# A change to a kernel

A Trainium2 kernel in raw Bass. Each change is traced through the code before it is run; then its result is given, and at the end why.

## The reference

~~~python
import numpy as np
import jax
import jax.numpy as jnp
def _softmax(x, axis=-1):
    return jax.nn.softmax(x, axis=axis)
def _gelu(x):
    return jax.nn.gelu(x, approximate=True)
def _silu(x):
    return jax.nn.silu(x)
def _sigmoid(x):
    return jax.nn.sigmoid(x)
def _layernorm(x, axis=-1, eps=1e-05):
    m = jnp.mean(x, axis=axis, keepdims=True)
    v = jnp.var(x, axis=axis, keepdims=True)
    return (x - m) / jnp.sqrt(v + eps)
def _scatter_add(tgt, idx, src, axis=0):
    return tgt.at[idx].add(src)
def _segment_sum(src, seg, n):
    return jax.ops.segment_sum(src, seg, n)
kernel_name = 'mk_adj_preln_d1_adj_r2_325dd4'
def setup_inputs(seed: int=0):
    np.random.seed(seed)
    _w = jnp.asarray
    def _rec_inputs():
        import jax
        import jax.numpy as jnp
        _gk = jax.random.key(seed)
        x = -7.135e-05 + 1 * jax.random.normal(jax.random.fold_in(_gk, 1), (128, 120, 512), jnp.float32)
        _a = jax.random.bernoulli(jax.random.fold_in(_gk, 2), 0.0666667, (120, 120))
        _a = jnp.logical_or(_a, jnp.swapaxes(_a, -1, -2))
        _af = _a.astype(jnp.float32)
        _d = jnp.maximum(_af.sum(-1), 1.0) ** (-0.5)
        _af = _af * _d[..., :, None] * _d[..., None, :]
        adj = _af
        return (x, adj)
    x, adj = _rec_inputs()
    def _L0_gnn_setup():
        import jax, jax.numpy as jnp
        import numpy as np
        B, N, D_IN, HID, D_OUT = (64, 120, 512, 128, 512)
        BN_EPS = 1e-05
        def _pw_conv(x, w, b):
            return jnp.einsum('bcl,oc->bol', x, w) + b[None, :, None]
        def _maxpool2(x):
            Bx, C, L = x.shape
            return x.reshape(Bx, C, L // 2, 2).max(axis=-1)
        key = jax.random.key(seed)
        ks = jax.random.split(key, 12)
        feats = jax.random.normal(ks[0], (B, N, D_IN), jnp.float32)
        R = jax.random.uniform(ks[1], (N, N), jnp.float32)
        A = 0.5 * (R + R.T) * (1.0 - jnp.eye(N, dtype=jnp.float32))
        s = lambda fan: 1.0 / np.sqrt(fan)
        return {'features': feats, 'A': A, 'W1': jax.random.normal(ks[2], (D_IN, HID), jnp.float32) * s(D_IN), 'b1': jnp.zeros((HID,), jnp.float32), 'W2': jax.random.normal(ks[3], (HID, D_OUT), jnp.float32) * s(HID), 'b2': jnp.zeros((D_OUT,), jnp.float32), 'g_w': jax.random.normal(ks[4], (HID, N), jnp.float32) * s(N), 'g_b': jnp.zeros((HID,), jnp.float32), 'th_w': jax.random.normal(ks[5], (HID, N), jnp.float32) * s(N), 'th_b': jnp.zeros((HID,), jnp.float32), 'ph_w': jax.random.normal(ks[6], (HID, N), jnp.float32) * s(N), 'ph_b': jnp.zeros((HID,), jnp.float32), 'wo_w': jax.random.normal(ks[7], (N, HID), jnp.float32) * s(HID), 'wo_b': jnp.zeros((N,), jnp.float32), 'bn_gamma': jax.random.normal(ks[8], (N,), jnp.float32), 'bn_beta': jnp.zeros((N,), jnp.float32), 'bn_mean': jnp.zeros((N,), jnp.float32), 'bn_var': jnp.ones((N,), jnp.float32)}
    _L0_gnn_all = _L0_gnn_setup()
    _L0_gnn_in = {k: v for k, v in _L0_gnn_all.items() if k in ('W1', 'b1', 'W2', 'b2', 'g_w', 'g_b', 'th_w', 'th_b', 'ph_w', 'ph_b', 'wo_w', 'wo_b', 'bn_gamma', 'bn_beta', 'bn_mean', 'bn_var')}
    del _L0_gnn_all
    return {'x': x, 'adj': adj, 'L0_gnn_W1': _L0_gnn_in['W1'], 'L0_gnn_b1': _L0_gnn_in['b1'], 'L0_gnn_W2': _L0_gnn_in['W2'], 'L0_gnn_b2': _L0_gnn_in['b2'], 'L0_gnn_g_w': _L0_gnn_in['g_w'], 'L0_gnn_g_b': _L0_gnn_in['g_b'], 'L0_gnn_th_w': _L0_gnn_in['th_w'], 'L0_gnn_th_b': _L0_gnn_in['th_b'], 'L0_gnn_ph_w': _L0_gnn_in['ph_w'], 'L0_gnn_ph_b': _L0_gnn_in['ph_b'], 'L0_gnn_wo_w': _L0_gnn_in['wo_w'], 'L0_gnn_wo_b': _L0_gnn_in['wo_b'], 'L0_gnn_bn_gamma': _L0_gnn_in['bn_gamma'], 'L0_gnn_bn_beta': _L0_gnn_in['bn_beta'], 'L0_gnn_bn_mean': _L0_gnn_in['bn_mean'], 'L0_gnn_bn_var': _L0_gnn_in['bn_var']}
def reference(x, adj, L0_gnn_W1, L0_gnn_b1, L0_gnn_W2, L0_gnn_b2, L0_gnn_g_w, L0_gnn_g_b, L0_gnn_th_w, L0_gnn_th_b, L0_gnn_ph_w, L0_gnn_ph_b, L0_gnn_wo_w, L0_gnn_wo_b, L0_gnn_bn_gamma, L0_gnn_bn_beta, L0_gnn_bn_mean, L0_gnn_bn_var):
    import jax
    import jax.numpy as jnp
    def _L0_gnn_ref(features, A, W1, b1, W2, b2, g_w, g_b, th_w, th_b, ph_w, ph_b, wo_w, wo_b, bn_gamma, bn_beta, bn_mean, bn_var):
        import jax, jax.numpy as jnp
        import numpy as np
        B, N, D_IN, HID, D_OUT = (64, 120, 512, 128, 512)
        BN_EPS = 1e-05
        def _pw_conv(x, w, b):
            return jnp.einsum('bcl,oc->bol', x, w) + b[None, :, None]
        def _maxpool2(x):
            Bx, C, L = x.shape
            return x.reshape(Bx, C, L // 2, 2).max(axis=-1)
        degv = A.sum(axis=0) + A.sum(axis=1) - jnp.diagonal(A)
        dinv = jax.lax.stop_gradient(degv ** (-0.5))
        Lap = jnp.diag(degv) - A
        Ln = dinv[:, None] * Lap * dinv[None, :]
        _, U = jnp.linalg.eigh(Ln)
        agg = jnp.einsum('vn,bvd->bnd', U, features)
        h = jax.nn.relu(agg @ W1 + b1)
        out = h @ W2 + b2
        x = out
        g_x = _maxpool2(_pw_conv(x, g_w, g_b)).transpose(0, 2, 1)
        theta_x = _pw_conv(x, th_w, th_b).transpose(0, 2, 1)
        phi_x = _maxpool2(_pw_conv(x, ph_w, ph_b))
        f = jnp.einsum('blc,bcm->blm', theta_x, phi_x)
        f_div_C = jax.nn.softmax(f, axis=-1)
        y = jnp.einsum('blm,bmc->blc', f_div_C, g_x).transpose(0, 2, 1)
        w_y = _pw_conv(y, wo_w, wo_b)
        inv_std = (bn_var + BN_EPS) ** (-0.5)
        w_y = (w_y - bn_mean[None, :, None]) * (inv_std * bn_gamma)[None, :, None] + bn_beta[None, :, None]
        z = w_y + x
        return jnp.einsum('nv,bvd->bnd', U, z) + z
    h = jnp.maximum(_layernorm(x, axis=-1), 0.0)
    x = x + _L0_gnn_ref(h, adj, L0_gnn_W1, L0_gnn_b1, L0_gnn_W2, L0_gnn_b2, L0_gnn_g_w, L0_gnn_g_b, L0_gnn_th_w, L0_gnn_th_b, L0_gnn_ph_w, L0_gnn_ph_b, L0_gnn_wo_w, L0_gnn_wo_b, L0_gnn_bn_gamma, L0_gnn_bn_beta, L0_gnn_bn_mean, L0_gnn_bn_var)
    return x
_drawn_inputs = setup_inputs
def setup_inputs(seed=0):
    import zlib
    import numpy as np
    out = dict(_drawn_inputs(seed))
    spreads = {'L0_gnn_b1': (0.0, 0.1),
     'L0_gnn_b2': (0.0, 0.1),
     'L0_gnn_g_b': (0.0, 0.1),
     'L0_gnn_th_b': (0.0, 0.1),
     'L0_gnn_ph_b': (0.0, 0.1),
     'L0_gnn_wo_b': (0.0, 0.1),
     'L0_gnn_bn_beta': (0.0, 0.1),
     'L0_gnn_bn_mean': (0.0, 0.1),
     'L0_gnn_bn_var': (1.0, 0.2)}
    factors = {}
    for name, (base, spread) in spreads.items():
        noise = np.random.default_rng([zlib.crc32(name.encode()), seed]).standard_normal(out[name].shape)
        drawn = base * np.exp(spread * noise) if base else spread * noise
        out[name] = jnp.asarray(drawn.astype(out[name].dtype))
    for name, factor in factors.items():
        out[name] = (out[name] * factor).astype(out[name].dtype)
    return out
~~~

## The kernel

This version passes the check below. Parts that the changes do not touch are left out, as marked.

~~~python
from contextlib import ExitStack
import numpy as np
import concourse.bass as bass
from concourse import mybir
from concourse.alu_op_type import AluOpType as ALU
F32, F32R = mybir.dt.float32, mybir.dt.float32r
ACT = mybir.ActivationFunctionType
AX = mybir.AxisListType.X
P = 128
N, D, HID, BATCH = 120, 512, 128, 128
N1 = N + 1
DC = D // P
HALF = D // 2
STEPS = N - 2
LEAF = 15
ROT = LEAF - 1
SWEEPS = 48
KS = 8
ROUNDS = 8
EPS = 2.0 ** -24
LN_EPS = 1e-5
BN_EPS = 1e-5
# ... lines 23 to 38 left out
    at, col, arrays = {}, 0, []
    for name, v in parts.items():
        at[name] = (col, col + v.shape[1])
# ... lines 42 to 45 left out
    def __init__(self, engine, sem):
        self.engine, self.sem, self.n = engine, sem, 0
    def mark(self, ins):
        self.n += 1
        ins.then_inc(self.sem, 1)
    def wait(self, back=0):
        if self.n > back:
            self.engine.wait_ge(self.sem, self.n - back)
    def link(self, ins):
        self.mark(ins)
        self.wait()
    def reset(self):
        self.wait()
        self.engine.sem_clear(self.sem)
        self.n = 0
def gnn_block(nc, x, adj, W1, b1, W2, b2, g_w, g_b, th_w, th_b, ph_w, ph_b, wo_w, wo_b,
              bn_gamma, bn_beta, bn_mean, bn_var, consts, out, dbg=None):
    _, at = shape_constants()
    with ExitStack() as ctx:
        def sb(name, *shape):
            return ctx.enter_context(nc.sbuf_tensor(name, list(shape), F32))
        def sbr(name, *shape):
            return ctx.enter_context(nc.sbuf_tensor(name, list(shape), F32R))
        def sem(name):
            return ctx.enter_context(nc.semaphore(name))
        bank = [ctx.enter_context(nc.psum_tensor(f"bank{i}", [P, 512], F32)) for i in range(8)]
        C = sb("C", P, consts.shape[1])
        def const(name):
            return C[:, at[name][0]:at[name][1]]
# ... lines 75 to 77 left out
        w1_sb = sb("w1_sb", P, DC, HID)
# ... lines 79 to 96 left out
        LQ = sb("LQ", P, 2 * N)
        M = sb("M", P, N + 2 + 2 * N)
        XC, EC, MI = slice(0, 1), slice(1, 2), slice(2, N + 2)
        MA, MQ = slice(N + 2, 2 * N + 2), slice(2 * N + 2, 3 * N + 2)
# ... lines 101 to 106 left out
        T = sb("T", P, 2 * N + 1)
        TD = sb("TD", P, 2 * N)
        QT = sb("QT", P, N)
        LT = sb("LT", P, 2 * LEAF + 1)
# ... lines 111 to 122 left out
        U = sb("U", P, N)
# ... lines 124 to 128 left out
        Y = sb("Y", P, BATCH * HID)
# ... lines 130 to 223 left out
        WEIGHTS = 18
        POOL0 = 4
        QC = slice(P, P + N)
        block = ctx.enter_context(nc.Block())
        def column(v, n):
            return v.rearrange("(n o) -> n o", o=1)
        @block.sync
        def _(sp):
# ... lines 232 to 239 left out
            sp.dma_start(wo_sb[0:N, :], wo_w).then_inc(s_w, 16)
            sp.dma_start(w1_sb[:, :, :], W1.rearrange("(c p) h -> p c h", p=P)).then_inc(s_w, 16)
            sp.dma_start(w2_sb[:, :], W2).then_inc(s_w, 16)
            sp.dma_start(b2_row[:, :], b2.rearrange("(o d) -> o d", o=1)).then_inc(s_w, 16)
            def load_ln(b, par, free):
                if free:
                    sp.wait_ge(s_yrelu, b - 1)
                    sp.wait_ge(s_ysq, b - 1)
                sp.dma_start(xin[0:N, par, :], x[bass.ds(b, 1), :, :].rearrange("o n d -> (o n) d")).then_inc(s_xl[par], 16)
# ... lines 249 to 253 left out
            def load_res(b, par, free):
                if free:
                    sp.wait_ge(s_res, b - 1)
                sp.dma_start(xres[0:N, par, :], x[bass.ds(b, 1), :, :].rearrange("o n d -> (o n) d")).then_inc(s_xr[par], 16)
            def store(b, par):
                sp.wait_ge(s_res, b + 1)
                sp.dma_start(out[bass.ds(b, 1), :, :].rearrange("o n d -> (o n) d"), res[0:N, par, :]).then_inc(s_st[par], 16)
# ... lines 261 to 275 left out
        def _(dve):
            ch = Chain(dve, s_v)
            TS, TT, STT = dve.tensor_scalar, dve.tensor_tensor, dve.scalar_tensor_tensor
            def dot(acc, a, b, op0=ALU.mult, op1=ALU.add, init=0.0):
                n = a.shape[-1]
                return dve.tensor_tensor_reduce(junk[0:1, 0:n], a, b, 1.0, init, op0, op1, acc)
            def absolute(to, a):
                return STT(out=to, in0=a, scalar=-1.0, in1=a, op0=ALU.mult, op1=ALU.max)
            def upper(to, a):
                return dve.tensor_copy(to, a)
            def lower(to, a, up):
                return TT(to, a, up.bitcast(F32), ALU.subtract)
# ... lines 288 to 292 left out
            A = A0[0:N, :]
# ... lines 294 to 370 left out
            def bisect(n, a, e, an, first_round=False):
# ... lines 372 to 416 left out
                if first_round:
# ... lines 418 to 422 left out
                    TT(Qs[:, :, :].rearrange("p i k -> p (i k)").rearrange("p (k j) -> p k j", k=KS),
                       cnt[:, :].unsqueeze(2).broadcast_to([P, KS, N]),
                       index.unsqueeze(1).broadcast_to([P, KS, N]), ALU.is_le).then_inc(s_ind, 1)
                    dve.wait_ge(s_cs, 1)
                    ch.link(TT(t1[0:N], bank[3][0:N, 0:1], wk[0:N], ALU.mult))
# ... lines 428 to 430 left out
                with dve.Fori(0, rounds) as r:
# ... lines 432 to 434 left out
                    ch.link(TS(cnt[:, :], cnt[:, :], row_no, None, ALU.is_le))
                    ch.link(dve.tensor_reduce(t1, cnt[:, :], AX, ALU.add))
                    ch.link(TT(t1, t1, wk, ALU.mult))
                    ch.mark(TT(lo, lo, t1, ALU.add))
# ... lines 439 to 442 left out
            def twisted(n, a, e, an):
                al, up, dn, ru, rd, z = (ev[:, i, 0:n] for i in range(6))
                ch.mark(TS(al, a, lam, None, ALU.subtract))
                ch.wait()
                ch.mark(dve.tensor_copy(dn[:, 0:1], al[:, 0:1]))
                ch.mark(dve.tensor_copy(up[:, n - 1:n], al[:, n - 1:n]))
                for i in range(1, n):
                    j = n - 1 - i
                    ch.wait(back=1)
                    ch.mark(dve.reciprocal(rd[:, i - 1:i], dn[:, i - 1:i]))
                    ch.wait(back=1)
                    ch.mark(dve.reciprocal(ru[:, j + 1:j + 2], up[:, j + 1:j + 2]))
                    ch.wait(back=1)
                    ch.mark(STT(out=dn[:, i:i + 1], in0=rd[:, i - 1:i], scalar=nE2[:, i:i + 1],
# ... lines 457 to 461 left out
                gam, oh2 = ev[:, 6, 0:n], ev[:, 7, 0:n]
                ch.mark(dve.reciprocal(rd[:, n - 1:n], dn[:, n - 1:n]))
                ch.mark(dve.reciprocal(ru[:, 0:1], up[:, 0:1]))
                ch.link(TT(gam, dn, up, ALU.add))
                ch.link(TT(gam, gam, al, ALU.subtract))
                ch.link(absolute(gam, gam))
                ch.link(dve.tensor_reduce(t0, gam, AX, ALU.min))
                ch.link(TS(oh2, gam, t0, None, ALU.is_le))
                ch.link(dve.tensor_tensor_scan(ev[:, 6, 1:n + 1], oh2, oh2, 0.0, ALU.max, ALU.max))
                ch.mark(dve.memset(ev[:, 6, 0:1], 0.0))
                ch.wait()
# ... lines 473 to 483 left out
                ch.link(TT(z, dn, up, ALU.add))
                ch.link(TT(z, z, oh2, ALU.subtract))
                ch.link(TT(al, z, z, ALU.mult))
                ch.link(dve.tensor_reduce(t0, al, AX, ALU.add))
            La, Le, Ln_ = LT[:, 0:LEAF], LT[:, LEAF:2 * LEAF], LT[:, LEAF + 1:2 * LEAF + 1]
            ch.mark(dve.memset(LT[:, :], 0.0))
            ch.mark(dve.memset(lf[:, :], 0.0))
            ch.wait()
            ch.mark(dve.tensor_copy(LT[:, 0:2 * LEAF].rearrange("p (g i) -> p g i", g=2),
                                    T[:, 0:2 * N].rearrange("p (g i) -> p g i", g=2)[:, :, 0:LEAF]))
            ch.mark(TS(t0, T[:, N + LEAF:N + LEAF + 1], -1.0, None, ALU.mult))
            ch.wait()
            ch.link(TT(t0, t0, T[:, N + LEAF:N + LEAF + 1], ALU.min))
            ch.link(TT(La[:, LEAF - 1:LEAF], La[:, LEAF - 1:LEAF], t0, ALU.add))
            bisect(LEAF, La, Le, Ln_)
            twisted(LEAF, La, Le, Ln_)
            ch.mark(dve.tensor_copy(lv[:, 0:1], lam))
            ch.link(dve.reciprocal(t1, t0))
            ch.mark(TS(lv[:, 1:2], ev[:, 0, 0:1], t1, None, ALU.mult))
            TS(lv[:, 2:3], ev[:, 0, LEAF - 1:LEAF], t1, None, ALU.mult).then_inc(s_setv, 1)
            LAM, W, L, oh, o, ohm, c, cL, q, Ln, Wn, Lk, Wk, keep, c2, rc, X1, X2, y, cs, csd, MSK, km = (
                lf[:, 16 * i:16 * i + LEAF] for i in range(23))
            assert 16 * 23 <= 400
            (Lmax, S, SW, rS, rSW, base, A1, dp, e2u, t3, rE, e2, d_l, d_m, dd, dlt, sd, sqd, root, den,
             rden, ns, f_, aa, nf, rem, act_, WG, fl, Gs, Gd, sgnS, lmin, fac, nz, bneg, nneg, Ls) = (
                lf[:, 400 + i:401 + i] for i in range(38))
            dve.wait_ge(s_tb, 2)
            ch.mark(dve.tensor_copy(lf[:, 0:48].rearrange("o (g i) -> o g i", g=3)[:, :, 0:LEAF],
                                    bank[3][0:1, 0:48].rearrange("o (g i) -> o g i", g=3)[:, :, 0:LEAF]))
            ch.mark(dve.memset(sgnS, 1.0))
            ch.mark(dve.memset(act_, 1.0))
            ch.mark(dve.memset(rem, float(LEAF)))
            ch.mark(dve.memset(MSK, 1.0))
            ch.wait()
            ch.link(dve.tensor_reduce(lmin, LAM, AX, ALU.min))
            ch.mark(TS(LAM, LAM, lmin, None, ALU.subtract))
            def dot2(to, acc, a, b, init=0.0):
                return dve.tensor_tensor_reduce(to, a, b, 1.0, init, ALU.mult, ALU.add, acc)
            ch.reset()
            with dve.Fori(0, SWEEPS // 3) as t:
                for s in (3 * t, 3 * t + 1, 3 * t + 2):
                    ch.wait()
                    ch.mark(dve.tensor_reduce(Lmax, L, AX, ALU.max))
                    ch.mark(dve.tensor_reduce(S, L, AX, ALU.add))
                    ch.wait(back=1)
                    ch.mark(STT(out=oh, in0=L, scalar=Lmax, in1=LAM, op0=ALU.is_ge, op1=ALU.mult))
                    ch.mark(dve.tensor_reduce(SW, W, AX, ALU.add))
                    ch.wait(back=1)
                    ch.mark(dve.tensor_reduce(base, oh, AX, ALU.max))
                    ch.mark(dve.reciprocal(rS, S))
                    ch.wait(back=1)
                    ch.mark(TT(o, LAM, base.broadcast_to([1, LEAF]), ALU.subtract))
                    ch.mark(TS(ohm, LAM, base, -1.0, ALU.is_equal, ALU.mult))
                    ch.wait(back=1)
                    ch.mark(dot(A1, o, L))
                    ch.mark(dve.reciprocal(rSW, SW))
                    ch.wait(back=1)
                    ch.mark(TT(dp, A1, rS, ALU.mult))
                    ch.mark(TT(Ln, L, rS.broadcast_to([1, LEAF]), ALU.mult))
                    ch.wait(back=1)
                    ch.mark(TT(c, o, dp.broadcast_to([1, LEAF]), ALU.subtract))
                    ch.mark(TT(Wn, W, rSW.broadcast_to([1, LEAF]), ALU.mult))
                    ch.wait(back=1)
                    ch.mark(TT(cL, c, Ln, ALU.mult))
                    ch.mark(STT(out=d_l, in0=dp, scalar=base, in1=lmin, op0=ALU.add, op1=ALU.add))
                    ch.wait(back=1)
                    ch.link(dot2(q, e2, cL, c, init=1e-30))
                    ch.mark(dve.tensor_tensor_reduce(X2, q, c, 1.0, 0.0, ALU.mult, ALU.add, t3))
                    ch.mark(dve.reciprocal(rE, e2))
                    ch.wait()
                    ch.link(STT(out=dlt, in0=t3, scalar=0.5, in1=rE, op0=ALU.mult, op1=ALU.mult))
                    STT(out=sqd, in0=dlt, scalar=dlt, in1=e2, op0=ALU.mult, op1=ALU.add).then_inc(s_lw, 1)
                    ch.mark(TS(sd, dlt, 0.0, 2.0, ALU.is_ge, ALU.mult))
                    ch.mark(STT(out=d_m, in0=dlt, scalar=2.0, in1=d_l, op0=ALU.mult, op1=ALU.add))
                    ch.wait(back=1)
                    ch.mark(TS(sd, sd, -1.0, None, ALU.add))
                    ch.wait(back=1)
                    ch.link(STT(out=dd, in0=d_m, scalar=EPS * EPS, in1=d_l, op0=ALU.mult, op1=ALU.mult))
                    dve.wait_ge(s_lr, s + 1)
                    ch.mark(STT(out=den, in0=root, scalar=sd, in1=dlt, op0=ALU.mult, op1=ALU.add))
                    ch.mark(absolute(dd, dd))
                    ch.wait(back=1)
                    ch.mark(dve.reciprocal(rden, den))
                    ch.wait(back=1)
                    ch.mark(STT(out=f_, in0=dd, scalar=e2, in1=act_, op0=ALU.is_ge, op1=ALU.mult))
                    ch.wait(back=1)
                    ch.mark(STT(out=ns, in0=rden, scalar=e2, in1=dp, op0=ALU.mult, op1=ALU.subtract))
                    ch.wait(back=1)
                    ch.mark(TT(aa, act_, f_, ALU.subtract))
                    ch.wait(back=1)
                    ch.mark(TS(c2, o, ns, 1e-8, ALU.add, ALU.add))
                    ch.mark(TS(nf, f_, -1.0, 1.0, ALU.mult, ALU.add))
                    ch.wait(back=1)
                    ch.mark(dve.reciprocal(rc, c2))
                    ch.mark(TS(keep, ohm, f_, 1.0, ALU.mult, ALU.add))
                    ch.mark(TT(y, c2, c2, ALU.mult))
                    ch.mark(STT(out=X1, in0=c, scalar=f_, in1=c, op0=ALU.mult, op1=ALU.mult))
                    ch.wait(back=3)
                    ch.mark(STT(out=X2, in0=rc, scalar=nf, in1=rc, op0=ALU.mult, op1=ALU.mult))
                    ch.wait(back=3)
                    ch.mark(TT(Lk, Ln, keep, ALU.mult))
                    ch.mark(dot2(csd, WG, c2, Wn))
                    ch.wait(back=2)
                    ch.mark(TT(X2, X2, X1, ALU.add))
                    ch.mark(TT(Wk, Wn, keep, ALU.mult))
                    ch.mark(TS(y, y, -1.0, aa, ALU.add, ALU.mult))
                    ch.wait(back=2)
                    ch.mark(TT(L, Lk, X2, ALU.mult))
                    ch.mark(TT(MSK, MSK, keep, ALU.mult))
                    ch.wait(back=2)
                    ch.mark(STT(out=W, in0=y, scalar=1.0, in1=Wk, op0=ALU.add, op1=ALU.mult))
                    ch.mark(TS(fl, WG, 0.0, -2.0, ALU.is_gt, ALU.mult))
                    ch.mark(TT(csd, c2, cs, ALU.subtract))
                    ch.mark(TT(Gd, WG, Gs, ALU.subtract))
                    ch.wait(back=2)
                    ch.mark(TS(fl, fl, aa, 1.0, ALU.mult, ALU.add))
                    ch.mark(TT(rem, rem, f_, ALU.subtract))
                    ch.wait(back=2)
                    ch.mark(STT(out=cs, in0=csd, scalar=aa, in1=cs, op0=ALU.mult, op1=ALU.add))
                    ch.mark(STT(out=Gs, in0=Gd, scalar=aa, in1=Gs, op0=ALU.mult, op1=ALU.add))
                    ch.wait(back=2)
                    ch.mark(TS(act_, rem, 2.5, None, ALU.is_gt))
                    ch.mark(TT(sgnS, sgnS, fl, ALU.mult))
                ch.reset()
            ch.wait()
            ch.link(TT(Wk, W, MSK, ALU.mult))
            ch.mark(dve.tensor_reduce(SW, Wk, AX, ALU.add))
            ch.mark(dve.tensor_reduce(Lmax, Wk, AX, ALU.max))
            ch.wait()
            ch.mark(dve.reciprocal(rSW, SW))
            ch.mark(STT(out=oh, in0=Wk, scalar=Lmax, in1=LAM, op0=ALU.is_ge, op1=ALU.mult))
            ch.mark(dot2(q, Ls, LAM, MSK))
            ch.wait()
            ch.link(dve.tensor_reduce(base, oh, AX, ALU.max))
            ch.link(TS(o, LAM, base, None, ALU.subtract))
            ch.link(dot(A1, o, Wk))
            ch.link(TS(dp, A1, rSW, None, ALU.mult))
            ch.mark(TS(c, o, dp, None, ALU.subtract))
            ch.mark(TS(d_l, dp, base, None, ALU.add))
            ch.wait()
            ch.mark(TT(cL, c, Wk, ALU.mult))
            ch.mark(TT(d_m, Ls, d_l, ALU.subtract))
            ch.wait()
            ch.link(dot2(q, e2u, cL, c))
            ch.mark(TS(e2, e2u, rSW, None, ALU.mult))
            ch.mark(TT(bneg, d_l, d_m, ALU.is_ge))
            ch.mark(TS(d_m, d_m, lmin, None, ALU.add))
            ch.link(TS(d_l, d_l, lmin, None, ALU.add))
            ch.link(STT(out=dd, in0=d_m, scalar=EPS * EPS, in1=d_l, op0=ALU.mult, op1=ALU.mult))
            ch.link(absolute(dd, dd))
            ch.mark(TT(nz, e2, dd, ALU.is_gt))
            ch.link(TS(cs, cs, 0.0, None, ALU.is_lt))
            ch.link(dot2(q, nneg, cs, MSK))
            ch.link(TS(nneg, nneg, -1.0, None, ALU.add))
            ch.link(TT(nneg, nneg, nneg, ALU.mult))
            ch.link(TS(nneg, nneg, -0.5, Gs, ALU.add, ALU.mult))
            ch.link(TS(fac, nneg, 0.0, 2.0, ALU.is_ge, ALU.mult))
            ch.link(TS(fac, fac, bneg, -1.0, ALU.mult, ALU.add))
            ch.link(TS(fac, fac, -1.0, None, ALU.add))
# ... lines 643 to 649 left out
            dve.wait_ge(s_setv, 8)
            ch.mark(dve.tensor_reduce(sgn[:, 0:8], al.rearrange("p (c i) -> p c i", i=LEAF), AX, ALU.add))
            ch.wait()
            ch.link(dve.tensor_tensor_scan(sgn[:, 8:16], sgn[:, 0:8], sgn[:, 0:8], 0.0, ALU.add, ALU.bypass))
            zc = z.rearrange("p (c i) -> p c i", i=LEAF)
            ac = a.rearrange("p (c i) -> p c i", i=LEAF)
            ec = e.rearrange("p (c i) -> p c i", i=LEAF)
            eN = an.rearrange("p (c i) -> p c i", i=LEAF)
            inA, E, zA, zB, c_, aE7, dA, dB, ndef, sg7, rz, thr = (sgn[:, 16 + 7 * i:23 + 7 * i] for i in range(12))
            ch.mark(TS(inA, sgn[:, 8:15], half, None, ALU.is_gt))
            ch.link(dve.tensor_copy(E, ec[:, 1:8, 0]))
            ch.mark(absolute(aE7, E))
            ch.link(TS(c_, E, 0.0, 2.0, ALU.is_ge, ALU.mult))
            ch.link(TS(c_, c_, -1.0, None, ALU.add))
            ch.link(TT(c_, c_, zc[:, 1:8, 0], ALU.mult))
            ch.link(TT(c_, c_, zc[:, 0:7, LEAF - 1], ALU.add))
            ch.mark(TT(zA, ec[:, 0:7, LEAF - 1], zc[:, 0:7, LEAF - 2], ALU.mult))
            ch.mark(TT(zB, eN[:, 1:8, 0], zc[:, 1:8, 1], ALU.mult))
            ch.mark(TT(dA, ac[:, 0:7, LEAF - 1], aE7, ALU.subtract))
            ch.mark(TT(dB, ac[:, 1:8, 0], aE7, ALU.subtract))
            ch.wait()
            ch.mark(TS(dA, dA, lam, None, ALU.subtract))
            ch.mark(TS(dB, dB, lam, None, ALU.subtract))
            ch.wait()
            ch.mark(dve.reciprocal(dA, dA))
            ch.mark(dve.reciprocal(dB, dB))
            ch.wait()
            ch.mark(TT(zA, zA, dA, ALU.mult))
            ch.mark(TT(zB, zB, dB, ALU.mult))
            ch.wait()
            ch.link(TT(zA, zA, zB, ALU.subtract))
            ch.link(TT(zA, zA, inA, ALU.mult))
            ch.link(TT(zA, zA, zB, ALU.add))
            ch.mark(absolute(zA, zA))
            ch.mark(absolute(zB, c_))
            ch.wait()
            ch.link(TT(zA, zA, zB, ALU.max))
            dve.wait_ge(s_setup, 2)
            ch.mark(dve.reciprocal(rz[:, 0:1], bi[:, 7:8]))
            ch.link(TT(zA, zA, aE7, ALU.mult))
            ch.link(TS(zA, zA, rz[:, 0:1], 2.0 ** 0.5, ALU.mult, ALU.mult))
# ... lines 691 to 693 left out
            ch.mark(TS(ndef, zA, thr[:, 0:1], None, ALU.is_gt))
            ch.link(TS(sg7, c_, 0.0, -2.0, ALU.is_ge, ALU.mult))
            ch.link(TS(sg7, sg7, 1.0, None, ALU.add))
            reach, nA, d1, nD = (sgn[:, 100 + 0:107], zA, zB, dA)
# ... lines 698 to 730 left out
            ch.link(TS(ve, var_, BN_EPS, None, ALU.add))
            TS(t8, wob_, mean_, None, ALU.subtract).then_inc(s_setv, 1)
            dve.wait_ge(s_setv, 11)
            dve.wait_ge(s_setup, 3)
# ... lines 735 to 756 left out
            def keep_out(b, par):
                dve.wait_ge(s_omm, b + 1)
                if not isinstance(b, int) or b >= 1:
                    dve.wait_ge(s_ol, b)
                TT(outA[0:N, :], bank[1][0:N, :], b2_all[0:N, :], ALU.add).then_inc(s_o, 1)
                if not isinstance(b, int) or b >= 2:
                    dve.wait_ge(s_fa, b - 1)
                dve.wait_ge(s_o, b + 1)
                upper(outH[0:N1, par, :], outA[0:N1, :]).then_inc(s_oh, 1)
            def lower_h(b, par):
                dve.wait_ge(s_h, b + 1)
                lower(hTL[:, par, :], hT[:, par, :], hTH[:, par, :]).then_inc(s_hl, 1)
            def lower_psi_g(b, par):
                dve.wait_ge(s_ps, b + 1)
                lower(psiL[0:N1, par, :], bank[2][0:N1, 0:HALF], psiH[0:N1, par, :]).then_inc(s_psl, 1)
                dve.wait_ge(s_gt, b + 1)
                lower(gTL[:, par, :, :], bank[3][:, 0:2 * N].rearrange("p (m n) -> p m n", m=2),
                      gTH[:, par, :, :]).then_inc(s_gtl, 1)
            def pool_phi(b, par):
                dve.wait_ge(s_phmm, b + 1)
                if not isinstance(b, int) or b >= 2:
                    dve.wait_ge(s_gtmm, b - 1)
                dve.tensor_reduce(phP[:, par, :], bank[2][:, :].rearrange("p (m t) -> p m t", t=2),
                                  AX, ALU.max).then_inc(s_ph, 1)
            def pool_g(b, par):
                dve.wait_ge(s_gmm, b + 1)
                dve.tensor_reduce(gP[:, par, :], bank[3][:, :].rearrange("p (m t) -> p m t", t=2),
                                  AX, ALU.max).then_inc(s_g, 1)
            def scores_max(b, par):
                dve.wait_ge(s_fmm, b + 1)
                for h in range(2):
                    dve.tensor_reduce(nmax[:, par, 2 * h:2 * h + 2],
                                      bank[4 + h][:, :].rearrange("p (c m) -> p c m", c=2),
                                      AX, ALU.max, negate=True).then_inc(s_mx, 1)
            def sums(b, par):
                dve.wait_ge(s_exp, DC * (b + 1))
                dve.reciprocal(rsum[:, par, :], ssum[:, par, :]).then_inc(s_rs, 1)
            def lower_probs(b, par):
                for m in range(2):
                    dve.wait_ge(s_pt, 2 * b + m + 1)
                    lower(prL[:, m, :], bank[6 + m][:, :], prH[:, m, :]).then_inc(s_ptl, 1)
            def residual(b, par):
                dve.wait_ge(s_fin, b + 1)
                dve.wait_ge(s_xr[par], 8 * (b + 2 - par))
                if not isinstance(b, int) or b >= 2:
                    dve.wait_ge(s_st[par], 8 * (b - par))
                TT(res[0:N, par, :], bank[0][0:N, :], xres[0:N, par, :], ALU.add).then_inc(s_res, 1)
# ... lines 804 to 833 left out
            def row_sum(b, par):
                act.wait_ge(s_xl[par], 8 * (b + 2 - par))
                if not isinstance(b, int) or b >= 1:
                    act.wait_ge(s_ysq, b)
                act.activation(scr[0:N, :], xin[0:N, par, :], ACT.Copy,
                               accum_out=st[0:N, par, 0:1]).then_inc(s_ysum, 1)
            def relu_squares(b, par):
                act.wait_ge(s_ymean, b + 1)
                if not isinstance(b, int) or b >= 2:
                    act.wait_ge(s_ytr, b - 1)
                act.activation(rl[0:N, par, :], xin[0:N, par, :], ACT.Relu,
                               bias=st[0:N, par, 1:2]).then_inc(s_yrelu, 1)
                act.wait_ge(s_ysum, b + 1)
                if not isinstance(b, int) or b >= 2:
                    act.wait_ge(s_pool, b + POOL0 - 1)
                act.activation(scr[0:N, :], xin[0:N, par, :], ACT.Square, bias=st[0:N, par, 1:2],
                               accum_out=st[0:N, par, 2:3]).then_inc(s_ysq, 1)
            def keep_relu_t(b, par):
                act.wait_ge(s_ytr, b + 1)
                if not isinstance(b, int) or b >= 2:
                    act.wait_ge(s_ymm, b - 1)
                act.activation(rlT[:, par, :, :], bank[7][:, 0:DC * N].rearrange("p (c n) -> p c n", c=DC),
                               ACT.Copy).then_inc(s_yev, 1)
            def keep_first(b, par):
                act.wait_ge(s_ymm, b + 1)
                act.wait_ge(s_yrstd, b + 1)
                act.activation(Y[0:N, bass.ds(b * HID, HID)], bank[1][0:N, 0:HID], ACT.Copy,
                               scale=st[0:N, par, 5:6]).then_inc(s_act, 1)
            def ln_turn(k, par):
                if not isinstance(k, int) or k >= 0:
                    keep_first(k, par)
                if not isinstance(k, int) or k + 3 < BATCH:
                    row_sum(k + 3, 1 - par)
                if not isinstance(k, int) or -2 <= k < BATCH - 2:
                    keep_relu_t(k + 2, par)
                if not isinstance(k, int) or k + 3 < BATCH:
                    relu_squares(k + 3, 1 - par)
# ... lines 871 to 886 left out
            def leaf_root(s):
                act.wait_ge(s_lw, s + 1)
                act.activation(lf[:, 418:419], lf[:, 417:418], ACT.Sqrt, bias=tiny[0:1]).then_inc(s_lr, 1)
# ... lines 890 to 895 left out
            def stage1(b, par):
                act.wait_ge(s_hmm, b + 1)
                if not isinstance(b, int) or b >= 2:
                    act.wait_ge(s_omm, b - 1)
                act.activation(hTH[:, par, :], bank[1][:, 0:N], ACT.Relu, bias=b1_col[:, :])
                act.activation(hT[:, par, :], bank[1][:, 0:N], ACT.Relu, bias=b1_col[:, :]).then_inc(s_h, 1)
            def stage1b(b, par):
                act.wait_ge(s_psmm, b + 1)
                if not isinstance(b, int) or b >= 2:
                    act.wait_ge(s_fmm, b - 1)
                act.activation(psiH[0:N1, par, :], bank[2][0:N1, 0:HALF], ACT.Copy).then_inc(s_ps, 1)
                act.wait_ge(s_gtmm, b + 1)
                if not isinstance(b, int) or b >= 2:
                    act.wait_ge(s_fin, b - 1)
                act.activation(gTH[:, par, :, :], bank[3][:, 0:2 * N].rearrange("p (m n) -> p m n", m=2),
                               ACT.Copy).then_inc(s_gt, 1)
            def softmax(b, par):
                if not isinstance(b, int) or b >= 1:
                    act.wait_ge(s_pn, 2 * b)
                    act.wait_ge(s_rs, b)
                for c in range(DC):
                    if c % 2 == 0:
                        act.wait_ge(s_mx, 2 * b + c // 2 + 1)
                    act.activation(pr[:, c, :], bank[4 + c // 2][:, HALF * (c % 2):HALF * (c % 2 + 1)],
                                   ACT.Exp, bias=nmax[:, par, c:c + 1],
                                   accum_out=ssum[:, par, c:c + 1]).then_inc(s_exp, 1)
            def stage2(b, par):
                if not isinstance(b, int) or b >= 1:
                    act.wait_ge(s_fin, b)
                for m in range(2):
                    act.wait_ge(s_ptmm, 2 * b + m + 1)
                    act.activation(prH[:, m, :], bank[6 + m][:, :], ACT.Copy).then_inc(s_pt, 1)
            def turn(b, par, more=True):
                if more:
                    stage1(b + 1, 1 - par)
                stage1b(b, par)
                if not isinstance(b, int) or b >= 1:
                    stage2(b - 1, 1 - par)
                softmax(b, par)
# ... lines 935 to 943 left out
        def _(pool):
# ... lines 945 to 970 left out
            def normalise(b, par):
                pool.wait_ge(s_rs, b + 1)
                if not isinstance(b, int) or b >= 1:
                    pool.wait_ge(s_ptmm, 2 * b)
                for c in range(0, DC, DC // 2):
                    half_ = slice(c, c + DC // 2)
                    pool.tensor_tensor(prn[:, half_, :], pr[:, half_, :],
                                       rsum[:, par, half_].unsqueeze(2).broadcast_to([P, DC // 2, HALF]),
                                       ALU.mult).then_inc(s_pn, 1)
            def fetch(b, par):
                pool.wait_ge(s_act, b + 1)
                if not isinstance(b, int) or b >= 2:
                    pool.wait_ge(s_hmm, b - 1)
                pool.tensor_copy(yb[0:N, par, :], Y[0:N, bass.ds(b * HID, HID)]).then_inc(s_yb, 1)
            def lower_out(b, par):
                pool.wait_ge(s_oh, b + 1)
                pool.tensor_tensor(outL[0:N1, par, :], outA[0:N1, :], outH[0:N1, par, :].bitcast(F32),
                                   ALU.subtract).then_inc(s_ol, 1)
            fetch(0, 0)
            lower_out(0, 0)
# ... lines 991 to 1005 left out
        def _(pe):
# ... lines 1007 to 1015 left out
            mm(tri[0:N, 0:N], ident[0:N, 0:N], LQ[0:N, 0:N], start=True, stop=True,
               skip_group_check=True)
            mm(triQ[0:N, 0:N], ident[0:N, 0:N], LQ[0:N, N:2 * N], start=True, stop=True,
               skip_group_check=True).then_inc(s_upd, 1)
            def transposes(b, par):
                pe.wait_ge(s_yrelu, b + 1)
                if not isinstance(b, int) or b >= 1:
                    pe.wait_ge(s_yev, b)
                for c in range(DC):
                    last_ = pe.transpose(bank[7][:, c * N:(c + 1) * N], rl[0:N, par, c * P:(c + 1) * P],
                                         ident[0:N, 0:N])
                last_.then_inc(s_ytr, 1)
            def first_begin(b, par):
                pe.wait_ge(s_yev, b + 1)
                if not isinstance(b, int) or b >= 1:
                    pe.wait_ge(s_act, b)
                for c in range(DC // 2):
                    mm(bank[1][0:N, 0:HID], rlT[:, par, c, :], w1_sb[:, c, :], start=c == 0, stop=False,
                       skip_group_check=True)
            def first_end(b, par):
                for c in range(DC // 2, DC):
                    last_ = mm(bank[1][0:N, 0:HID], rlT[:, par, c, :], w1_sb[:, c, :], start=False,
                               stop=c == DC - 1, skip_group_check=True)
                last_.then_inc(s_ymm, 1)
            transposes(0, 0)
            transposes(1, 1)
            pe.wait_ge(s_pool, POOL0)
            first_begin(0, 0)
            first_end(0, 0)
            with pe.Fori(0, STEPS // 2) as t:
                for par in range(2):
                    k = 2 * t + par
                    pe.wait_ge(s_x, 2 * k + 1)
                    pe.wait_ge(s_e, 2 * k + 1)
                    mm(RS[0:1, 0:1], M[0:N, XC], M[0:N, XC], start=True, stop=True).then_inc(s_xx, 1)
                    mm(RD[0:1, 0:2], M[0:N, XC], M[0:N, 0:2], start=True, stop=True).then_inc(s_xd, 1)
                    pe.wait_ge(s_x, 2 * k + 2)
                    mm(R[0:1, 0:2 * N], M[0:N, XC], M[0:N, 2:2 * N + 2], start=True, stop=True,
                       skip_group_check=True).then_inc(s_px, 1)
                    pe.wait_ge(s_e, 2 * k + 2)
                    mm(R2[0:1, 0:2 * N], M[0:N, EC], M[0:N, N + 2:3 * N + 2], start=True,
                       stop=True).then_inc(s_pe, 1)
                    pe.wait_ge(s_sq, k + 1)
                    mm(RS[0:1, QC], M[0:N, XC], M[0:N, MQ], start=True, stop=True,
                       skip_group_check=True).then_inc(s_pq, 1)
                    transposes(k + 2, par)
                    first_begin(k + 1, 1 - par)
                    pe.wait_ge(s_uv, 2 * k + 2)
                    mm(tri[0:N, 0:N], nvrow[0:1, :], pq[0:1, 0:N], start=False, stop=True,
                       skip_group_check=True)
                    mm(tri[0:N, 0:N], pq[0:1, 0:N], nvrow[0:1, :], start=False, stop=True,
                       skip_group_check=True)
                    mm(triQ[0:N, 0:N], nvrow[0:1, :], pq[0:1, N:2 * N], start=False, stop=True,
                       skip_group_check=True).then_inc(s_upd, 1)
                    first_end(k + 1, 1 - par)
            pe.wait_ge(s_setv, 5)
            mm(bank[3][:, 0:2 * N], ones[0:N, :], TD[0:N, :], start=True, stop=True).then_inc(s_tb, 1)
            for k in range(STEPS, BATCH):
                if k + 2 < BATCH:
                    transposes(k + 2, k % 2)
                if k + 1 < BATCH:
                    first_begin(k + 1, (k + 1) % 2)
                    first_end(k + 1, (k + 1) % 2)
            pe.wait_ge(s_setv, 6)
            for i in range(3):
                l_ = pe.transpose(bank[3][0:1, 16 * i:16 * i + LEAF], lv[0:LEAF, i:i + 1], ident[0:LEAF, 0:LEAF])
            l_.then_inc(s_tb, 1)
            pe.wait_ge(s_ind, 1)
            for i in range(KS):
                l_ = mm(bank[3][0:N, 0:1], Qs[:, :, :].rearrange("p i k -> p (i k)")[0:N, i * N:(i + 1) * N],
                        ones[0:N, 0:1], start=i == 0, stop=i == KS - 1)
            l_.then_inc(s_cs, 1)
# ... lines 1088 to 1105 left out
            def parts(to, a, b, start=True, stop=True):
                for i, (p, q) in enumerate(((0, 0), (1, 0), (0, 1))):
                    l_ = mm(to, a[p], b[q], start=start and i == 0, stop=stop and i == 2)
                return l_
            def h_of(b, par):
                if not isinstance(b, int) or b >= 1:
                    pe.wait_ge(s_o, b)
                pe.wait_ge(s_yb, b + 1)
                mm(bank[1][:, 0:N], yb[0:N, par, :], U[0:N, :], start=True, stop=True).then_inc(s_hmm, 1)
            def out_of(b, par):
                pe.wait_ge(s_hl, b + 1)
                parts(bank[1][0:N, :], (hTH[:, par, :], hTL[:, par, :]), (w2H[:, :], w2L[:, :])).then_inc(s_omm, 1)
# ... lines 1118 to 1132 left out
            def psi_gt(b, par):
                pe.wait_ge(s_ph, b + 1)
                mm(bank[2][0:N1, 0:HALF], thb[:, :], phP[:, par, :], start=True, stop=True).then_inc(s_psmm, 1)
                pe.wait_ge(s_g, b + 1)
                for m in range(2):
                    l_ = mm(bank[3][:, m * N:(m + 1) * N], gP[:, par, m * P:(m + 1) * P], woU[:, :],
                            start=True, stop=True)
                l_.then_inc(s_gtmm, 1)
            def scores(b, par):
                pe.wait_ge(s_psl, b + 1)
                if not isinstance(b, int) or b >= 1:
                    pe.wait_ge(s_exp, DC * b)
                for c in range(DC):
                    cs_ = slice(c * P, (c + 1) * P)
                    l_ = parts(bank[4 + c // 2][:, HALF * (c % 2):HALF * (c % 2 + 1)],
                               (outH[0:N1, par, cs_], outL[0:N1, par, cs_]),
                               (psiH[0:N1, par, :], psiL[0:N1, par, :]))
                l_.then_inc(s_fmm, 1)
            def turn_probs(b, par):
                if not isinstance(b, int) or b >= 1:
                    pe.wait_ge(s_ptl, 2 * b)
                for h in range(2):
                    pe.wait_ge(s_pn, 2 * b + h + 1)
                    for m in range(2):
                        for c in range(h * DC // 2, (h + 1) * DC // 2):
                            l_ = pe.transpose(bank[6 + m][:, c * P:(c + 1) * P],
                                              prn[:, c, m * P:(m + 1) * P], ident[:, :])
                        if h == 1:
                            l_.then_inc(s_ptmm, 1)
            def final_a(b, par):
                if not isinstance(b, int) or b >= 1:
                    pe.wait_ge(s_res, b)
                parts(bank[0][0:N, :], (fwH[0:N1, 2, 0:N], fwL[0:N1, 2, 0:N]),
                      (outH[0:N1, par, :], outL[0:N1, par, :]), stop=False).then_inc(s_fa, 1)
            def final_b(b, par):
                pe.wait_ge(s_gtl, b + 1)
                for m in range(2):
                    pe.wait_ge(s_ptl, 2 * b + m + 1)
                    l_ = parts(bank[0][0:N, :], (gTH[:, par, m, :], gTL[:, par, m, :]),
                               (prH[:, m, :], prL[:, m, :]), start=False, stop=m == 1)
                l_.then_inc(s_fin, 1)
# ... lines 1174 to 1197 left out
_INS = ["x", "adj", "L0_gnn_W1", "L0_gnn_b1", "L0_gnn_W2", "L0_gnn_b2", "L0_gnn_g_w", "L0_gnn_g_b",
        "L0_gnn_th_w", "L0_gnn_th_b", "L0_gnn_ph_w", "L0_gnn_ph_b", "L0_gnn_wo_w", "L0_gnn_wo_b",
        "L0_gnn_bn_gamma", "L0_gnn_bn_beta", "L0_gnn_bn_mean", "L0_gnn_bn_var"]
def kernel(**inputs):
# ... lines 1202 to 1207 left out
    for name in _INS:
        a = _np.ascontiguousarray(inputs[name])
        arrays[f"in_{name}_dram"] = a
        args.append(nc.dram_tensor(f"in_{name}_dram", a.shape, _mybir.dt.from_np(a.dtype), kind="ExternalInput").ap())
    consts, _ = shape_constants()
    arrays["consts_dram"] = consts
    args.append(nc.dram_tensor("consts_dram", consts.shape, _mybir.dt.float32, kind="ExternalInput").ap())
    args.append(nc.dram_tensor("out_0_dram", (BATCH, N, D), _mybir.dt.float32, kind="ExternalOutput").ap())
# ... lines 1216 to 1219 left out
~~~

## The check

Each version is built for the chip and then run in the instruction-level simulator with its race detector on. The run must end, and the outputs must be finite and agree with the reference within bounds. A version can fail by a data race, a semaphore race, a deadlock, NaN or inf, wrong values, a read of memory that it has not written, or a refusal by the build. The simulator fills memory that was never written with NaN and refuses most reads of bytes that still belong to an earlier tile.

## Change 1, to the kernel above

~~~diff
--- before.py
+++ after.py
@@ -1060,6 +1060,8 @@
                        skip_group_check=True).then_inc(s_pq, 1)
                     transposes(k + 2, par)
                     first_begin(k + 1, 1 - par)
+                    for _ in range(4):
+                        mm(bank[1][:, 256:384], w1_sb[:, 0, :], w1_sb[:, 0, :], start=True, stop=True, skip_group_check=True)
                     pe.wait_ge(s_uv, 2 * k + 2)
                     mm(tri[0:N, 0:N], nvrow[0:1, :], pq[0:1, 0:N], start=False, stop=True,
                        skip_group_check=True)
~~~

### Trace

1. The diff has one hunk, in the PE stream. Inside `for par in range(2)`, after `first_begin(k + 1, 1 - par)` and before `pe.wait_ge(s_uv, 2 * k + 2)`, it adds four matmuls. Each writes `bank[1][:, 256:384]` (128 partitions, bytes 1024 to 1535 of bank 1) from `w1_sb[:, 0, :]` as both operands, with `start=True, stop=True, skip_group_check=True`. No semaphore is added or moved.

2. Operand legality. Stationary and moving are both `[128, 128]` F32 in SBUF, and the product is `[128, 128]`. The output is 128 fp32 columns inside one 2 KiB bank. The passing loop already gives one buffer as both operands in `mm(RS[0:1, 0:1], M[0:N, XC], M[0:N, XC], ...)`. Shape and memory are legal for TensorE.

3. Is `w1_sb` loaded by then? It is written by `sp.dma_start(w1_sb[:, :, :], ...).then_inc(s_w, 16)`. The wait on `s_w` is in lines left out. However, `first_begin(0, 0)`, before the loop, reads `w1_sb[:, 0, :]` over all 128 partitions on the same engine, as does the call just ahead of the new lines. The new read touches no byte that the preceding read of `c = 0` does not. It adds no new load dependency.

4. Can another engine be in bank 1 at that moment? The reader of this phase is `keep_first`, which reads `bank[1][0:N, 0:HID]` after `act.wait_ge(s_ymm, b + 1)`. At k = 0 `first_begin(1, 1)` waits `s_act >= 1`, so `keep_first(0)` has finished. `keep_first(1)` needs `s_ymm >= 2`, which comes from `first_end(1, 1)`, issued later. PE matmuls complete in program order, so the four fillers are done by then. At k = 117 the same holds with `s_act >= 118` and `s_ymm >= 119`. The printed first-layer accesses show no collision. The banks behind `tri`, `triQ`, `R`, `R2`, `RS` and `RD` are named in lines left out.

5. Does anything read columns 256:384 as data? `keep_first` takes only columns 0:128. Later, `h_of` and `out_of` open bank 1 with `start=True` before their readers. The filler values themselves are not consumed by printed code in this phase.

6. Does the filler disturb the group that is open in columns 0:128? `first_begin` issues c = 0 with `start=c == 0` and c = 1 with `start=False, stop=False`. `first_end` issues c = 2 and c = 3 with `start=False`. The sum of four 128-row chunks is therefore half finished where the new lines stand. The Trainium skill's PSUM page states that a first matmul clears the written bits over the whole 2 KiB bank on every quadrant that it writes, whichever columns it names, and keeps the data. The output `bank[1][:, 256:384]` covers all four quadrants, including the partitions 0 to 119 of the open group.

7. Trip k = 0, b = 1. After c = 0 and c = 1, columns 0:128 hold the two-chunk sum with bits set. The first filler clears the bank's bits and sets only those of columns 256:384; the other three do the same. Then `first_end(1, 1)` runs c = 2 with `start=False`: its bits are clear, so it overwrites. c = 3 finds them set and adds. The result is chunks 2 and 3 only. `skip_group_check=True` removes the group check on these matmuls, and the skill says that the chip raises no error.

8. Middle and last trips. At k = 59, b = 60 loses chunks 0 and 1 likewise; at k = 117, b = 118 does. Batch 0 is computed before the loop and batch 119 onward in `for k in range(STEPS, BATCH)`, where `first_begin` and `first_end` are adjacent. So batches 1 to 118 are damaged.

9. Does the damage reach the output? `keep_first` copies the truncated product, scaled by `st[..., 5:6]`, into `Y`; `fetch` copies it to `yb`; `h_of` multiplies it with `U`. Half of the 512 features are missing from `agg @ W1` for 118 of 128 batches. The lost terms are comparable in size to those kept, far beyond rounding. They remain finite, since c = 2 overwrites with real data.

10. The eigen-solver chain is not shown to depend on bank 1; the `tri` updates stand after the fillers and keep their waits. No semaphore count changes, so no hang or semaphore race follows.

11. Weighing: the certain fault, on every schedule, is the clearing of the open group's bits between `first_begin` and `first_end`, and no line reopens or repairs that sum. The race and space questions closed. The forecast is a run that ends with finite but wrong outputs in batches 1 to 118.

Verdict before the run: it gives wrong values (chance of passing: 7 in 100).

### Result

The version gave wrong values.

~~~text
output 0 (128, 120, 512): relative error 3.644e-01 (under 2e-2 is asked for); farthest at (85, 0, 258): -4.563440322875977 for 3.051720142364502
~~~

## Trying a fix

Steps 6 to 9 found this fault. The farthest element, (85, 0, 258), lies in batch 85, within the predicted 1 to 118, and 3.644e-01 is finite error far above 2e-2. The fillers must stand where no bank 1 group is open or being read.

~~~diff
--- before.py
+++ after.py
@@ -1060,7 +1060,8 @@
                        skip_group_check=True).then_inc(s_pq, 1)
                     transposes(k + 2, par)
-                    first_begin(k + 1, 1 - par)
+                    pe.wait_ge(s_act, k + 1)
                     for _ in range(4):
                         mm(bank[1][:, 256:384], w1_sb[:, 0, :], w1_sb[:, 0, :], start=True, stop=True, skip_group_check=True)
+                    first_begin(k + 1, 1 - par)
                     pe.wait_ge(s_uv, 2 * k + 2)
                     mm(tri[0:N, 0:N], nvrow[0:1, :], pq[0:1, 0:N], start=False, stop=True,
~~~

The fillers now precede the `start=True` matmul of `first_begin`, so no partial sum is open when they clear bits. The wait `s_act >= k + 1` keeps them behind `keep_first(k)`, whose producer `first_end` was issued earlier; `first_begin` already asks for that count, so no new cycle arises. No increment changes. The remaining risk is a bank 1 use in lines left out, which the first run gave no sign of. Chance of passing: 95 in 100.

The patched version passed the check.

The run confirms that the fillers are harmless ahead of `first_begin` in the simulator; the patched version was not run on a chip. The patch cures the fault and keeps all four matmuls, but gives up their place between `first_begin` and the `s_uv` wait. "The fillers must stand where no bank 1 group is open" is too strong: by the bit rule, `start=False` in the old place clears nothing. No run tested that.

## Why change 1 failed

The deciding rule is from the Trainium skill's PSUM page: a first matmul clears the written bits, not the data, over the whole bank on each quadrant that it writes. Before the change, the PE work printed between the two halves of the group wrote only `tri` and `triQ`, with `start=False`, which clears no bits.

A chip would be harmed too: the page gives this clearing as measured on trn2, with no error raised.

The trace in hindsight. The forecast was right, and step 6 decided it, with step 7 following the clear to the surviving chunks. Recounted: columns 256 to 383 are bytes 1024 to 1535; k = 0 to 117 gives batches 1 to 118, which is 118 of 128; at k = 117 the waits are `s_act` 118 and `s_ymm` 119. The first result settles step 9: the lost chunks reach the output, and the values are finite. Step 3 leaned on `s_w` waits left out, but closed by the preceding read of the same bytes. Step 4 left the banks behind `tri` and the other names open; neither run reported a collision in the simulator. The patched version passed with all four fillers still in the loop, which fits a fault that lay in their place inside the open group.

To carry over. When a matmul with `start=True` is added to a bank, check whether an accumulation group is still open in any column of that bank on the same quadrants; disjoint columns do not protect it.
